# A change to a kernel

A Trainium2 kernel in raw Bass. Each change is traced through the code before it is run; then its result is given, and at the end why.

## The inputs

From the reference program:

~~~python
kernel_name = 'mk_adaln_attn_ffn_d2_seqx_r8_71c9fd'
~~~

The reference program's inputs, by name, type and shape:

~~~text
x: float32 [64, 32, 512]
itok_B_78_3631: int32 [64]
itok_B_0_4: int32 [64]
itok_B_6_15: int32 [64]
itok_B_0_7: int32 [64]
L0_cond_log_dt: float32 [32]
L0_cond_C: float32 [32, 64, 2]
L0_cond_log_A_real: float32 [32, 64]
L0_cond_A_imag: float32 [32, 64]
L0_cond_D: float32 [32]
L0_attn_wq: float32 [512, 6144]
L0_attn_wkv: float32 [512, 8256]
L0_attn_wo: float32 [4096, 512]
L0_cond2_weight: float32 [512, 512]
L0_cond2_bias: float32 [512]
L0_cond2_lora_A: float32 [5, 512, 32]
L0_cond2_lora_B: float32 [512, 32]
L0_ffn_w_gate: float32 [8, 170, 64]
L0_ffn_w_up: float32 [8, 170, 64]
L0_ffn_w_down: float32 [8, 64, 170]
L1_cond_base_weight: float32 [512, 512]
L1_cond_base_bias: float32 [512]
L1_cond_lora_A_w: float32 [32, 16, 512]
L1_cond_lora_B_w: float32 [32, 512, 16]
L1_attn_bv_q: float32 [4, 128]
L1_attn_bv_k: float32 [4, 128]
L1_attn_bv_v: float32 [4, 128]
L1_cond2_W: float32 [512, 512]
L1_cond2_Wr: float32 [8, 512]
L1_cond2_A: float32 [8, 16, 512]
L1_cond2_B: float32 [8, 512, 16]
L1_ffn_W_base: float32 [512, 512]
L1_ffn_b_base: float32 [512]
L1_ffn_W_router: float32 [8, 512]
L1_ffn_b_router: float32 [8]
L1_ffn_lora_A: float32 [8, 512, 16]
L1_ffn_lora_B: float32 [8, 16, 512]
~~~

## The kernel

This version passes the check below. Parts that the changes do not touch are left out, as marked.

~~~python
from contextlib import ExitStack
import numpy as np
import concourse.bass as bass
from concourse import mybir
F32 = mybir.dt.float32
F32R = mybir.dt.float32r
I32 = mybir.dt.int32
U32 = mybir.dt.uint32
ACT = mybir.ActivationFunctionType
ALU = mybir.AluOpType
AX_X = mybir.AxisListType.X
P = 128
BATCH, SEQ, DIM = 64, 32, 512
TOK = BATCH * SEQ
KC = DIM // P
TT = 512
NT = TOK // TT
# ... lines 18 to 29 left out
HID = OCT * OH
HT = -(-HID // P)
HTP = -(-HT // NT) * NT
TERN_DOWN = HTP // NT * DIM // 2
TERN = [(0, HID), (HID, HID), (2 * HID, TERN_DOWN), (2 * HID + TERN_DOWN, TERN_DOWN)]
# ... lines 35 to 62 left out
def constant_table():
# ... lines 64 to 77 left out
    fields = {
# ... lines 79 to 81 left out
        "feature": P * np.arange(KC)[None] + (P - 1 - p)[:, None],
# ... lines 83 to 108 left out
def build_program(nc, t):
    _, CONST = constant_table()
    ctx = ExitStack()
    with ctx:
# ... lines 113 to 124 left out
        def const(name):
            a, b = CONST[name]
            return consts[:, a:b]
# ... lines 128 to 147 left out
        s4d_and_convolution(nc, t, sb, sem, const, consts, resid, psum, kernel_rows, kept, later, y_hi, y_lo, wraw, raw_loaded)
        attention(nc, t, sb, sem, const, mm3, resid, psum, kept, y_hi, y_lo, wraw, raw_loaded)
        attn.close()
        later["ranks_raw"], later["ranks"] = overlaid(ctx, "ranks", [P, 4, TT])
        octonion_ffn(nc, t, sb, sem, overlaid, const, mm3, resid, psum, kept_raw, kept, later)
        layer_one(nc, t, sb, sem, const, mm3, resid, psum, kept_raw, kept, later)
def wait_apart(engine, semaphore, value, passed):
    engine.wait_ge(semaphore, value)
    engine.sem_inc(passed, 1)
def chained(engine, semaphore):
    n = [0]
    def then(ins):
        n[0] += 1
        ins.then_inc(semaphore, 1)
        engine.wait_ge(semaphore, n[0])
    def tt(out, a, b, op):
        then(engine.tensor_tensor(out, a, b, op))
    def ts(out, a, s1, s2, op0, op1=None):
        then(engine.tensor_scalar(out, a, s1, s2, op0, *(() if op1 is None else (op1,))))
    def stt(out, a, s, b, op0, op1):
        then(engine.scalar_tensor_tensor(out=out, in0=a, scalar=s, in1=b, op0=op0, op1=op1))
    return then, tt, ts, stt
def exp_minus_1(then, tt, ts, stt, engine, x, em1, two_k, tmp):
    t0, t1, t2 = tmp
    ts(t0, x, 1.4426950408889634, MAGIC, ALU.mult, ALU.add)
    ts(t0, t0, MAGIC, None, ALU.subtract)
    stt(t1, t0, -LN2_HI, x, ALU.mult, ALU.add)
    stt(t1, t0, -LN2_LO, t1, ALU.mult, ALU.add)
    ts(t0, t0, 127.0, 8388608.0, ALU.add, ALU.mult)
    then(engine.tensor_copy(two_k.bitcast(I32), t0))
    ts(t2, t1, 1 / 40320.0, 1 / 5040.0, ALU.mult, ALU.add)
# ... lines 179 to 182 left out
    ts(t0, two_k, 1.0, None, ALU.subtract)
    tt(em1, t2, t0, ALU.add)
def s4d_and_convolution(nc, t, sb, sem, const, consts, resid, psum, kernel_rows, kept, later, y_hi, y_lo, wraw,
                        raw_loaded):
    ctx = ExitStack()
    with ctx:
# ... lines 189 to 191 left out
        PB, NCB = TT // (KC * BATCH), 4
# ... lines 193 to 198 left out
        lensi = sb(ctx, "lensi", [P, BATCH], I32)
        lens = sb(ctx, "lens", [P, BATCH])
        mask = sb(ctx, "mask", [P, KC, BATCH])
# ... lines 202 to 206 left out
        skip = sb(ctx, "skip", [LI, SEQ * LJ])
# ... lines 208 to 210 left out
        prm_in, params_in, x_in, const_in = (sem(ctx, n) for n in ("prm_in", "params_in", "x_in", "const_in"))
        step, pool_step = sem(ctx, "s4d_step"), sem(ctx, "pool_step")
        small_ready, ct_ready = sem(ctx, "small_ready"), sem(ctx, "ct_ready")
        trig_ready, trig_done = sem(ctx, "trig_ready"), sem(ctx, "trig_done")
        mag_ready, mag_done = sem(ctx, "mag_ready"), sem(ctx, "mag_done")
        factors_ready, kernels_done = sem(ctx, "factors_ready"), sem(ctx, "kernels_done")
# ... lines 217 to 220 left out
        conv_done, bank_free = sem(ctx, "conv_done"), sem(ctx, "bank_free")
# ... lines 222 to 231 left out
        def low_part(it, k, s):
            at = bass.ds(it * (PB * NCB) + (k * PB + s), 1)
# ... lines 234 to 237 left out
        def _(sp):
            sp.dma_start(prm[:], t["s4d"]).then_inc(prm_in, 16)
            sp.dma_start(consts[:], t["consts"]).then_inc(const_in, 16)
            sp.dma_start(skip[:], t["skip"]).then_inc(params_in, 16)
            sp.dma_start(lensi[:], t["lengths"]).then_inc(params_in, 16)
# ... lines 243 to 273 left out
            store_rows(1)
            load_four(HALF // NB - 1)
            sp.wait_ge(rows_stored, 48)
            with sp.Fori(HALF // NB, SEQ // NB) as it:
                load_four(it)
        @block.vector
        def _(dve):
            then, tt, ts, stt = chained(dve, step)
            def per_lag(a, n):
                return a.unsqueeze(2).broadcast_to([P, a.shape[1], n])
            def per_position(a, n=HALF):
                return a.unsqueeze(1).broadcast_to([P, n, a.shape[1]])
            dve.wait_ge(prm_in, 16)
            logs = prm[:, 0:2, :].rearrange("p a h -> p (a h)")
            exp_minus_1(then, tt, ts, stt, dve, logs, sk[:, 0, :], sk[:, 1, :], [sk[:, i, :] for i in (2, 3, 4)])
            ts(sk[:, 0, :], sk[:, 0, :], 1.0, None, ALU.add)
            stt(da, ar, -1.0, dt, ALU.mult, ALU.mult)
            dve.sem_inc(small_ready, 1)
            tt(db, ai, dt, ALU.mult)
            ang, turn = sk[:, 7, :], sk[:, 2, :]
            then(dve.tensor_copy(ang[:, 0:SEQ], db))
            ts(ang[:, SEQ:], db, 0.5, None, ALU.mult)
            ts(turn, ang, 0.15915494309189535, MAGIC, ALU.mult, ALU.add)
            ts(turn, turn, MAGIC, None, ALU.subtract)
            for part in TWO_PI:
                stt(ang, turn, -part, ang, ALU.mult, ALU.add)
            ts(ang, ang, PI_IN, -PI_IN, ALU.min, ALU.max)
            dve.sem_inc(small_ready, 1)
            dve.wait_ge(const_in, 16)
            tt(mag[:], per_lag(da, LI + LJ), per_position(const("lags")[:, LI:], SEQ), ALU.mult)
            dve.sem_inc(mag_ready, 1)
            tt(sk[:, 3, 0:SEQ], ar, ar, ALU.mult)
            tt(sk[:, 4, 0:SEQ], ai, ai, ALU.mult)
            tt(sk[:, 3, 0:SEQ], sk[:, 3, 0:SEQ], sk[:, 4, 0:SEQ], ALU.add)
            then(dve.reciprocal(inv, sk[:, 3, 0:SEQ]))
            dve.sem_inc(small_ready, 1)
            def tables(half, between=None):
                part = slice(half * HALF, (half + 1) * HALF)
                th, tn = theta[:, part, :], turns[:, part, :]
                tt(th, per_lag(db[:, part], NW), per_position(const("lags")), ALU.mult)
                stt(tn, th, 0.15915494309189535, per_position(const("turns")), ALU.mult, ALU.add)
                if between:
                    between()
                ts(tn, tn, MAGIC, MAGIC, ALU.add, ALU.subtract)
                for p in TWO_PI:
                    stt(th, tn, -p, th, ALU.mult, ALU.add)
                tt(th, th, per_position(const("angles")), ALU.add)
                ts(th, th, PI_IN, -PI_IN, ALU.min, ALU.max)
                dve.sem_inc(trig_ready, 1)
            def factors(half):
                part = slice(half * HALF, (half + 1) * HALF)
                dve.wait_ge(trig_done, half + 2)
                tt(right[:, part, :], theta[:, part, 2 * LI:], mag[:, part, LI:], ALU.mult)
                dve.wait_ge(ct_ready, 1)
                lf, tn = left[:, part, :], turns[:, part, 0:LI]
                tt(lf, theta[:, part, 0:LI], per_lag(ctr[:, part], LI), ALU.mult)
                tt(tn, theta[:, part, LI:2 * LI], per_lag(cti[:, part], LI), ALU.mult)
                tt(lf, lf, tn, ALU.add)
                tt(lf, lf, mag[:, part, 0:LI], ALU.mult)
                dve.sem_inc(factors_ready, 1)
            def kernels(half):
                dve.wait_ge(kernels_done, half + 1)
                cols = slice(half * HALF * LJ, (half + 1) * HALF * LJ)
                tt(rows[:, cols], psum[0:LI, 5 + half, :], skip[:, cols], ALU.add)
                dve.sem_inc(rows_ready, 1)
            def mask_turn(it):
                for k in range(NCB):
                    dve.wait_ge(conv_done, it * NCB + (k + 1))
                    dve.wait_ge(ymask_free, it * NCB + (k + 1))
                    dve.tensor_tensor(ymask[:, k % 2, :].rearrange("p (s n) -> p s n", s=PB),
                                      psum[:, k, :].rearrange("p (s n) -> p s n", s=PB),
                                      mask[:].rearrange("p c b -> p (c b)").unsqueeze(1)
                                      .broadcast_to([P, PB, KC * BATCH]), ALU.mult).then_inc(masked, 1)
                    dve.wait_ge(masked, it * NCB + (k + 1))
                    dve.sem_inc(bank_free, 1)
                    if k:
                        second_low(it, k - 1)
                second_low(it, NCB - 1)
            def second_low(it, k):
                dve.wait_ge(y_hi_done, it * (PB * NCB) + (k * PB + PB))
# ... lines 354 to 368 stand in the diff
            then(dve.tensor_reduce(ffn[:, 4:7], base, AX_X, ALU.add, apply_absolute_value=True))
            stt(l1[:, 32:44], l1[:, 20:32], -1.0, l1[:, 20:32], ALU.mult, ALU.max)
            dve.sem_inc(sums_ready, 1)
            ts(l1[:, 44:56], l1[:, 20:32], 0.0, 2.0, ALU.is_ge, ALU.mult)
            ts(l1[:, 44:56], l1[:, 44:56], 1.0, None, ALU.subtract)
            then(dve.tensor_copy(ids[:], ids_i[:]))
            for k in range(2):
                ts(later["label_mask"][:, k, :], ids[:, 0:BATCH], const("labeler")[:, k:k + 1], 0.5, ALU.is_equal, ALU.mult)
            rows_f = ids[:, BATCH:BATCH + BATCH // ABATCH]
            ts(rows_f, rows_f, 0.0, ADA - 1.0, ALU.max, ALU.min)
            ts(rows_f, rows_f, float(AR), const("adapter_rank"), ALU.mult, ALU.add)
            then(dve.tensor_copy(later["rows"][:], rows_f))
            lang = later["lang"][:]
            tt(lang, ids[:, BATCH + BATCH // ABATCH:].unsqueeze(2).broadcast_to([P, TOK // P, NE]),
               const("iota").unsqueeze(1).broadcast_to([P, TOK // P, NE]), ALU.is_equal)
            ts(lang, lang, 5.0, None, ALU.mult)
            with dve.Fori(1, SEQ // (PB * NCB) - 1) as it:
                mask_turn(it)
            dve.wait_ge(sums_done, 2)
            ts(ffn[:, 10:13], psum[:, 4, 0:3], 1.0 / float(OCT * OH * OD), None, ALU.mult)
            ts(ffn[:, 13:16], ffn[:, 10:13], 0.5, None, ALU.mult)
            ts(ffn[:, 16:19], ffn[:, 10:13], -0.5, None, ALU.mult)
            stt(l1[:, 32:44], psum[:, 4, 4:16], 1.0 / P, l1[:, 44:56], ALU.mult, ALU.mult)
            tt(l1[:, 8:12], l1[:, 32:36], l1[:, 36:40], ALU.mult)
            then(dve.tensor_copy(l1[:, 12:16], l1[:, 40:44]))
            mask_turn(SEQ // (PB * NCB) - 1)
        @block.scalar
        def _(act):
            act.wait_ge(small_ready, 2)
            act.activation(sk[:, 8, :], sk[:, 7, :], ACT.Sin).then_inc(trig_done, 1)
            act.wait_ge(mag_ready, 1)
            act.activation(mag[:], mag[:], ACT.Exp).then_inc(mag_done, 1)
            def sines(half):
                part = slice(half * HALF, (half + 1) * HALF)
                act.wait_ge(trig_ready, half + 1)
                act.activation(theta[:, part, :], theta[:, part, :], ACT.Sin).then_inc(trig_done, 1)
            sines(0)
            for p in range(NT):
                act.wait_ge(raw_loaded[p], 16)
                at = slice(p * PIECE, (p + 1) * PIECE)
                act.activation(kept[:, 0, at], wraw[:, at], ACT.Copy).then_inc(w0_hi_done, 1)
            sines(1)
            with act.Fori(0, SEQ // (PB * NCB)) as it:
                for k in range(NCB):
                    act.wait_ge(masked, it * NCB + (k + 1))
                    for s in range(PB):
                        dst = y_hi[:].rearrange("p c (b s) -> p c b s", s=SEQ)[:, :, :, bass.ds(it * (PB * NCB) + (k * PB + s), 1)]
                        act.activation(dst.rearrange("p c b s -> p c (b s)"), ymask[:, k % 2, s * KC * BATCH:(s + 1) * KC * BATCH]
                                       .rearrange("p (c b) -> p c b", c=KC), ACT.Copy).then_inc(y_hi_done, 1)
        @block.gpsimd
        def _(pool):
            then, tt, ts, _ = chained(pool, pool_step)
            def stt(out, a, scalar, other, op0, op1):
                ts(b, a, scalar, None, op0)
                tt(out, b, other, op1)
            pool.wait_ge(small_ready, 1)
            em1, vers, e1r, e1i, cosb, ur, ui, a, b = (sk[:, i, 0:SEQ] for i in range(9, 18))
            exp_minus_1(then, tt, ts, stt, pool, da, em1, vers, [e1r, e1i, cosb])
            pool.wait_ge(trig_done, 1)
            s1, s2 = sk[:, 8, 0:SEQ], sk[:, 8, SEQ:]
            tt(vers, s2, s2, ALU.mult)
            ts(vers, vers, -2.0, None, ALU.mult)
            ts(cosb, vers, 1.0, None, ALU.add)
            tt(e1r, em1, cosb, ALU.mult)
            tt(e1r, e1r, vers, ALU.add)
            ts(e1i, em1, 1.0, None, ALU.add)
            tt(e1i, e1i, s1, ALU.mult)
            tt(ur, cr, e1r, ALU.mult)
            tt(a, ci, e1i, ALU.mult)
            tt(ur, ur, a, ALU.subtract)
            tt(ui, cr, e1i, ALU.mult)
            tt(a, ci, e1r, ALU.mult)
            tt(ui, ui, a, ALU.add)
            pool.wait_ge(small_ready, 3)
            tt(a, ui, ai, ALU.mult)
            tt(b, ur, ar, ALU.mult)
            tt(a, a, b, ALU.subtract)
            tt(a, a, inv, ALU.mult)
            ts(ctr, a, 2.0, None, ALU.mult)
            tt(a, ur, ai, ALU.mult)
# ... lines 449 to 451 left out
            ts(cti, a, -2.0, None, ALU.mult)
            pool.sem_inc(ct_ready, 1)
# ... lines 454 to 457 left out
            pool.sem_inc(ymask_free, 2)
            with pool.Fori(0, SEQ // (PB * NCB)) as it:
                for k in range(NCB):
                    pool.wait_ge(y_hi_done, it * (PB * NCB) + (k * PB + PB - 1))
                    pool.tensor_tensor(*low_part(it, k, 0), ALU.subtract).then_inc(ymask_free, 1)
        @block.tensor
        def _(pe):
            def kernels(half):
                pe.wait_ge(factors_ready, half + 1)
                for h in range(HALF):
                    mm = pe.matmul(psum[0:LI, 5 + half, h * LJ:(h + 1) * LJ], left[:, half * HALF + h, :],
                                   right[:, half * HALF + h, :], start=True, stop=True)
                mm.then_inc(kernels_done, 1)
            def convolve(it):
                for k in range(NCB):
                    pe.wait_ge(bank_free, it * NCB + (k + 1))
                    for s in range(PB):
                        h = k * PB + s
                        pe.wait_ge(hankel_in[h % NB], it * (16 * PB * NCB // NB) + 16 * (h // NB + 1))
                        for d in range(KC):
                            n = KC - d
                            u = resid[:].rearrange("p c (b s) -> p c b s", s=SEQ)[:, 0:n, :, bass.ds(it * (PB * NCB) + h, 1)]
# ... lines 480 to 485 left out
            kernels(0)
            pe.wait_ge(x_in, 16 * KC)
            convolve(0)
            kernels(1)
            with pe.Fori(1, SEQ // (PB * NCB) - 1) as it:
                convolve(it)
            pe.wait_ge(sums_ready, 1)
            pe.matmul(psum[:, 4, 0:3], const("ones"), ffn[:, 4:7], start=True, stop=True).then_inc(sums_done, 1)
            pe.matmul(psum[:, 4, 4:16], const("ones"), l1[:, 32:44], start=True, stop=True).then_inc(sums_done, 1)
            convolve(SEQ // (PB * NCB) - 1)
def attention(nc, t, sb, sem, const, mm3, resid, psum, kept, y_hi, y_lo, wraw, raw_loaded):
# ... lines 497 to 500 left out
    with ctx:
# ... lines 502 to 537 left out
        def _(pool):
            pool.memset(w_hi[1][:, OOFF:].bitcast(F32), 0.0).then_inc(out_cleared, 1)
            pool.memset(w_lo[1][:, OOFF:].bitcast(F32), 0.0).then_inc(out_cleared, 1)
            pool.sem_inc(lo_split, NT)
# ... lines 542 to 550 left out
        def _(act):
# ... lines 552 to 572 left out
            act.sem_inc(hi_split, NT)
            act.sem_inc(proj_free, 3)
# ... lines 575 to 580 left out
        def _(dve):
# ... lines 582 to 592 left out
            def softmax(S):
                n = [0]
                def then(ins):
                    n[0] += 1
                    ins.then_inc(soft_step, 1)
                    dve.wait_ge(soft_step, S * NSOFT + n[0])
                dve.wait_ge(scores_done, S + 1)
                blocks = psum[:, 3:5, :].rearrange("p a (s n) -> p (a s) n", n=P)
                for b in range(P // SEQ):
                    q = slice(b * SEQ, (b + 1) * SEQ)
                    ins = dve.scalar_tensor_tensor(
                        out=sc[q, :, :], in0=blocks[q, :, b * SEQ:(b + 1) * SEQ], scalar=SCALE0,
                        in1=const("causal_add")[q, :].unsqueeze(1).broadcast_to([SEQ, NBK, SEQ]),
# ... lines 606 to 622 left out
            dve.sem_inc(tail_free, 3)
            dve.wait_ge(cleared, 2)
            dve.sem_inc(prob_ready, 1)
# ... lines 626 to 705 left out
def octonion_ffn(nc, t, sb, sem, overlaid, const, mm3, resid, psum, kept_raw, kept, later):
    ctx = ExitStack()
    with ctx:
# ... lines 709 to 724 left out
        tern_in = [sem(ctx, f"tern_in{i}") for i in range(len(TERN))]
        tern_step, tern_ready, signed = sem(ctx, "tern_step"), sem(ctx, "tern_ready"), sem(ctx, "signed")
# ... lines 727 to 731 left out
            sem(ctx, n) for n in ("up_done", "gate_done", "hid_done", "h_hi_done", "h_ready"))
        down_done, down_free = sem(ctx, "down_done"), sem(ctx, "down_free")
        raw_in = sem(ctx, "l1_raw_in")
        passed = sem(ctx, "ffn_passed")
        A_OFF, B_OFF = KC * DIM, KC * DIM + KC * LAB * LR
        LINKS = 2 * len(TERN)
        def c2(off, n=P):
            return c2_hi[:, off:off + n], c2_lo[:, off:off + n]
        def piece(k):
            return work[:, TERN[k][0]:TERN[k][0] + TERN[k][1]]
        def tern_dst(k, tile, up, down):
            if k < 2:
                return up[:, k, bass.ds(tile, 1), :].rearrange("p c n -> p (c n)")
            w = TERN[k][1]
            return down[:, bass.ds(tile * (2 * w) + (k - 2) * w, w)]
        def cols(a, c, tile):
            return a[:, c, bass.ds(tile * TT, TT)]
        s_gate, s_up, s_down = small[:, 10:11], small[:, 11:12], small[:, 12:13]
        with nc.Block() as block:
            @block.sync
            def _(sp):
                def load(tile, k):
                    a, w = TERN[k]
                    sp.dma_start(piece(k), t["oct_w"][bass.ds(tile, 1), :, a:a + w].rearrange("g p n -> (g p) n")
                                 ).then_inc(tern_in[k], 16)
                for k in range(len(TERN)):
                    load(0, k)
                with sp.Fori(1, NT) as tile:
                    for k in range(len(TERN)):
                        sp.wait_ge(tern_ready, tile * len(TERN) + (k + 1 - len(TERN)))
                        load(tile, k)
                sp.wait_ge(z_done, NT * KC)
                raw = kept_raw[:].rearrange("p a n -> p (a n)")
                for a, b in L1_PIECES:
                    sp.dma_start(raw[:, a:b], t["l1_w"][:, a:b]).then_inc(raw_in, 16)
                sp.wait_ge(raw_in, 16 * len(L1_PIECES))
            @block.scalar
            def _(act):
                def x_high(tile):
                    for c in range(KC):
                        wait_apart(act, x_used, tile * KC + (c + 1), passed)
                        act.activation(x_hi[:, c, :], cols(resid, c, tile), ACT.Copy).then_inc(x_hi_done, 1)
                def z_high(tile, c):
                    if c == 0:
                        wait_apart(act, up_done, tile * HT, passed)
                    act.activation(z_hi[:, c, :], cols(zf, c, tile), ACT.Copy).then_inc(z_hi_done, 1)
                def ranks_high(tile):
                    act.wait_ge(masked, tile * 3 + 3)
                    act.activation(rank_hi, rank, ACT.Copy).then_inc(rank_hi_done, 1)
                def save_z(tile):
                    for m in range(KC):
                        wait_apart(act, z_done, tile * KC + (m + 1), passed)
                        act.activation(cols(zf, m, tile), psum[:, 4 + m, :], ACT.Identity,
                                       bias=small[:, m:m + 1]).then_inc(z_saved, 1)
                def hidden(tile, last):
                    for h in range(HT):
                        r = min(P, HID - h * P)
                        act.wait_ge(up_done, tile * HT + (h + 1))
                        act.activation(gate[0:r, h % 2, :], psum[0:r, 2 * (h % 2), :], ACT.Silu,
                                       scale=s_gate[0:r, :]).then_inc(gate_done, 1)
                        if h == HT - 1 and not last:
                            z_high(tile + 1, 0)
                        act.wait_ge(hid_done, tile * HT + (h + 1))
                        act.activation(h_hi[0:r, h % 3, :], hid[0:r, h % 3, :], ACT.Copy).then_inc(h_hi_done, 1)
                    if not last:
                        for c in range(1, KC):
                            z_high(tile + 1, c)
                act.sem_inc(z_saved, KC)
                x_high(0)
                with act.Fori(0, NT - 1) as tile:
                    ranks_high(tile)
                    x_high(tile + 1)
                    save_z(tile)
                ranks_high(NT - 1)
                act.wait_ge(x_used, KC * (NT + 1))
                for c in range(KC):
                    act.activation(z_hi[:, c, :], zf[:, c, 0:TT], ACT.Copy).then_inc(z_hi_done, 1)
                save_z(NT - 1)
                with act.Fori(0, NT - 1) as tile:
                    hidden(tile, False)
# ... lines 812 to 819 stand in the diff
                def z_low(tile, c):
                    dve.wait_ge(z_hi_done, tile * KC + (c + 1))
                    dve.tensor_tensor(cols(z, c, tile), cols(zf, c, tile), z_hi[:, c, :].bitcast(F32),
                                      ALU.subtract).then_inc(z_ready, 1)
                for i in range(2):
                    dve.tensor_copy(fifth_a.rearrange("p (c a r) -> p c a r", c=KC, a=2)[:, :, i, :],
                                    kept[:, i, A_OFF:B_OFF].bitcast(F32).rearrange("p (c r) -> p c r", c=KC)[:, :, P:]
                                    ).then_inc(fifth_ready, 1)
                x_low(0)
                def ternary(tile, k):
                    w = min(k, 2)
                    dve.wait_ge(tern_in[k], tile * 16 + 16)
                    dst = tern_dst(k, tile, up_raw, down_raw)
                    dve.tensor_scalar(dst, piece(k), small[:, 13 + w:14 + w], None, ALU.is_gt).then_inc(tern_step, 1)
                    dve.wait_ge(tern_step, tile * LINKS + (2 * k + 1))
                    dve.scalar_tensor_tensor(out=dst, in0=piece(k), scalar=small[:, 16 + w:17 + w], in1=dst,
                                             op0=ALU.is_lt, op1=ALU.subtract).then_inc(tern_step, 1)
                    dve.wait_ge(tern_step, tile * LINKS + (2 * k + 2))
                    dve.sem_inc(tern_ready, 1)
                def mask_ranks(tile):
                    def mine(k, rows):
                        return label_mask[0:rows, k, bass.ds(tile * BPT, BPT)].unsqueeze(2).broadcast_to([rows, BPT, SEQ])
                    for k, dst, rows in ((0, rank, P), (1, fifth, 2 * LR)):
                        dve.wait_ge(rank_done, tile * 2 + (k + 1))
                        dve.tensor_tensor(dst.rearrange("p (b s) -> p b s", s=SEQ),
                                          psum[0:rows, k, :].rearrange("p (b s) -> p b s", s=SEQ), mine(k, rows),
                                          ALU.mult).then_inc(masked, 1)
                    dve.wait_ge(masked, tile * 3 + 2)
                    dve.tensor_tensor(rank[0:2 * LR, :], rank[0:2 * LR, :], fifth, ALU.add).then_inc(masked, 1)
                    dve.wait_ge(rank_hi_done, tile + 1)
                    dve.tensor_tensor(rank_lo, rank, rank_hi.bitcast(F32), ALU.subtract).then_inc(rank_ready, 1)
                def hidden(tile, last):
                    for h in range(HT):
                        r = min(P, HID - h * P)
                        dve.wait_ge(gate_done, tile * HT + (h + 1))
                        dve.scalar_tensor_tensor(out=hid[0:r, h % 3, :], in0=psum[0:r, 2 * (h % 2) + 1, :],
                                                 scalar=s_up[0:r, :], in1=gate[0:r, h % 2, :],
                                                 op0=ALU.mult, op1=ALU.mult).then_inc(hid_done, 1)
                        dve.wait_ge(h_hi_done, tile * HT + (h + 1))
                        dve.tensor_tensor(h_lo[0:r, h % 3, :], hid[0:r, h % 3, :], h_hi[0:r, h % 3, :].bitcast(F32),
                                          ALU.subtract).then_inc(h_ready, 1)
                    if not last:
                        for c in range(KC):
                            z_low(tile + 1, c)
                    for m in range(KC):
                        dve.wait_ge(down_done, tile * KC + (m + 1))
                        part = cols(resid, m, tile)
                        dve.scalar_tensor_tensor(out=part, in0=psum[:, 4 + m, :], scalar=s_down, in1=part,
# ... lines 868 to 876 stand in the diff
                for c in range(KC):
                    z_low(0, c)
                dve.sem_inc(down_free, KC)
                with dve.Fori(0, NT - 1) as tile:
                    hidden(tile, False)
                hidden(NT - 1, True)
            @block.gpsimd
            def _(pool):
                with pool.Fori(0, NT) as tile:
                    for k in range(len(TERN)):
                        pool.wait_ge(tern_ready, tile * len(TERN) + (k + 1))
                        w = TERN[k][1]
                        src, dst = tern_dst(k, tile, up_raw, down_raw), tern_dst(k, tile, up, down)
                        if k < 2:
                            run, sign = OH, const("sign_up")[:, bass.ds(tile * OCT, OCT)]
                        else:
                            run, sign = OD, const("sign_down")[:, bass.ds(tile * (2 * w // OD) + (k - 2) * (w // OD), w // OD)]
                        pool.tensor_tensor(dst.rearrange("p (k o) -> p k o", o=run),
                                           src.rearrange("p (k o) -> p k o", o=run),
                                           sign.unsqueeze(2).broadcast_to([P, w // run, run]), ALU.mult).then_inc(signed, 1)
                pool.wait_ge(z_done, NT * KC)
                gather_adapters(pool, t, later, 0)
            @block.tensor
            def _(pe):
                pe.sem_inc(x_used, KC)
                pe.wait_ge(fifth_ready, 2)
                with pe.Fori(0, NT) as tile:
                    for c in range(KC):
                        pe.wait_ge(x_ready, tile * KC + (c + 1))
                        x = x_hi[:, c, :], x_lo[:, c, :]
                        mm = mm3(pe, psum[:, 0, :], c2(A_OFF + c * LAB * LR), x, c == 0, c == KC - 1)
                        if c == KC - 1:
                            mm.then_inc(rank_done, 1)
                        for i in range(2):
                            mm = pe.matmul(psum[0:2 * LR, 1, :], fifth_a[:, c * 2 * LR:(c + 1) * 2 * LR], x[i],
                                           start=(c == 0 and i == 0), stop=(c == KC - 1 and i == 1))
                        if c == KC - 1:
                            mm.then_inc(rank_done, 1)
                    for c in range(KC):
                        x = x_hi[:, c, :], x_lo[:, c, :]
                        for m in range(KC):
                            if c == 0:
                                pe.wait_ge(z_saved, tile * KC + (m + 1))
                            mm = mm3(pe, psum[:, 4 + m, :], c2(c * DIM + m * P), x, c == 0, False)
                        mm.then_inc(x_used, 1)
# ... lines 922 to 928 stand in the diff
                        if h >= 2:
                            pe.wait_ge(hid_done, tile * HT + (h - 1))
                        for c in range(KC):
                            if h == 0:
                                pe.wait_ge(z_ready, tile * KC + (c + 1))
                            for w in range(2):
                                out = psum[0:r, 2 * (h % 2) + w, :]
                                wt = up[:, w, c, h * P:h * P + r]
                                pe.matmul(out, wt, z_hi[:, c, :], start=(c == 0), stop=False)
                                mm = pe.matmul(out, wt, cols(z, c, tile), start=False, stop=(c == KC - 1))
                        mm.then_inc(up_done, 1)
                    def down_product(h):
                        r = min(P, HID - h * P)
# ... lines 942 to 947 stand in the diff
                            wt = down[0:r, h * DIM + m * P:h * DIM + (m + 1) * P]
                            pe.matmul(psum[:, 4 + m, :], wt, h_hi[0:r, h % 3, :], start=(h == 0), stop=False)
                            mm = pe.matmul(psum[:, 4 + m, :], wt, h_lo[0:r, h % 3, :], start=False, stop=(h == HT - 1))
                            if h == HT - 1:
                                mm.then_inc(down_done, 1)
                    gate_up(0)
                    gate_up(1)
                    for h in range(2, HT):
                        gate_up(h)
                        down_product(h - 2)
                    down_product(HT - 2)
                    down_product(HT - 1)
def layer_one(nc, t, sb, sem, const, mm3, resid, psum, kept_raw, kept, later):
    NM = 2
    ctx = ExitStack()
    with ctx:
        w_raw = kept_raw[:].rearrange("p a n -> p (a n)")
        w_lo = kept[:].rearrange("p a n -> p (a n)")
        w_hi = sb(ctx, "w1_hi", [P, L1_COLS], F32R)
        x_hi, x_lo = (sb(ctx, n, [P, KC, TT], F32R) for n in ("x1_hi", "x1_lo"))
        r_hi, r_lo = (sb(ctx, n, [P, TT], F32R) for n in ("r_hi", "r_lo"))
        wide = sb(ctx, "wide", [P, KC, TT])
        misc = sb(ctx, "misc", [P, 2, TT])
        rank, gate_T = misc[:, 0, :], misc[:, 1, :]
        bound, tok, att = (sb(ctx, n, [P, KC, TT]) for n in ("bound", "tok", "att"))
        logit_rows = sb(ctx, "logit_rows", [2 * NE, TT])
        routers = sb(ctx, "routers", [P, NM, KC, 2, NE], F32R)
        a_raw, b_raw = later["ranks_raw"][:, 0:AGROUPS, :], later["ranks_raw"][:, AGROUPS:, :]
        a_hi, a_lo, b_hi, b_lo = (sb(ctx, n, [P, AGROUPS, DIM], F32R) for n in ("a_hi", "a_lo", "b_hi", "b_lo"))
        small, lang = later["l1"], later["lang"]
        gat = sb(ctx, "gat", [P, 12, SUBS * NE])
        gat_i = sb(ctx, "gat_i", [P, SUBS * NE], U32)
        spread = sb(ctx, "spread", [P, SUBS, NE, ER])
        l1_hi_done, l1_ready, prep_step = sem(ctx, "l1_hi_done"), sem(ctx, "l1_ready"), sem(ctx, "prep_step")
        l1_pool_ready = sem(ctx, "l1_pool_ready")
        gathered = later["gathered"]
        a_turned, a_hi_done, a_ready = sem(ctx, "a_turned"), sem(ctx, "a_hi_done"), sem(ctx, "a_ready")
        b_hi_done, b_ready = sem(ctx, "b_hi_done"), sem(ctx, "b_ready")
        x_used, x0_ready = sem(ctx, "x1_used"), sem(ctx, "x0_ready")
        x_hi_done, x_ready = sem(ctx, "x1_hi_done"), sem(ctx, "x1_ready")
        rank_done, rank_masked = sem(ctx, "rank1_done"), sem(ctx, "rank_masked")
        r_hi_done, r_ready = sem(ctx, "r_hi_done"), sem(ctx, "r_ready")
        base_done, wide_done, bound_done = sem(ctx, "base_done"), sem(ctx, "wide_done"), sem(ctx, "bound_done")
        wide_free = sem(ctx, "wide_free")
        rows_done, rows_saved = sem(ctx, "rows_done"), sem(ctx, "rows_saved")
        turned, tok_done, s_done, sig_done, att_done = (
            sem(ctx, n) for n in ("turned", "tok_done", "s_done", "sig_done", "att_done"))
        pv_done, resid_done = sem(ctx, "pv1_done"), sem(ctx, "resid_done")
        logits_done, gate_step, e_done = sem(ctx, "logits_done"), sem(ctx, "gate_step"), sem(ctx, "e_done")
        spread_done, gateT_done, gateT_copied = sem(ctx, "spread_done"), sem(ctx, "gateT_done"), sem(ctx, "gateT_copied")
        h_done, gated, g_hi_done, g_ready = (sem(ctx, n) for n in ("h_done", "gated", "g_hi_done", "g_ready"))
        moe_done, c_hi_done, c_ready = sem(ctx, "moe_done"), sem(ctx, "c_hi_done"), sem(ctx, "c_ready")
        out_ready, out_stored = sem(ctx, "out_ready"), sem(ctx, "out_stored")
        act_passed, dve_passed = sem(ctx, "act_passed"), sem(ctx, "dve_passed")
        pe_passed = sem(ctx, "pe_passed")
        def wt(block, off, n=P):
            a = L1_AT[block] + off
            return w_hi[:, a:a + n], w_lo[:, a:a + n]
        def mine(tile, m):
            return resid[:, m, bass.ds(tile * TT, TT)]
        NG, NS = 19, 21
        with nc.Block() as block:
            @block.sync
            def _(sp):
                sp.sem_inc(wide_free, 1)
                with sp.Fori(0, NT) as tile:
                    for m in range(KC):
                        sp.wait_ge(out_ready, tile * KC + (KC + m + 1))
                        sp.dma_start(t["out"][m * P:(m + 1) * P, bass.ds(tile * TT, TT)], wide[:, m, :]).then_inc(out_stored, 16)
                    sp.wait_ge(out_stored, tile * (16 * KC) + 16 * KC)
                    sp.sem_inc(wide_free, 1)
            @block.gpsimd
            def _(pool):
                def low_parts(tile):
                    for c in range(KC):
                        pool.wait_ge(x_hi_done, tile * 2 * KC + (c + 1))
                        pool.tensor_tensor(x_lo[:, c, :], mine(tile, c), x_hi[:, c, :].bitcast(F32),
                                           ALU.subtract).then_inc(x0_ready, 1)
                    pool.wait_ge(b_hi_done, tile + 1)
                    pool.tensor_tensor(b_lo[:], b_raw, b_hi[:].bitcast(F32), ALU.subtract).then_inc(b_ready, 1)
# ... lines 1028 to 1098 left out
            def _(dve):
                def gate_chain(tile, first):
                    k = [0]
                    def then(*several):
                        for ins in several:
                            k[0] += 1
                            ins.then_inc(gate_step, 1)
                        dve.wait_ge(gate_step, tile * (NG + NS) + (first + k[0]))
# ... lines 1107 to 1115 left out
                def top2_gates(tile):
# ... lines 1117 to 1122 left out
                    dve.sem_inc(dve_passed, 1)
                    then(*[dve.max(top[:, s, :], lg[:, s, :]) for s in range(SUBS)])
                    dve.sem_inc(dve_passed, 1)
# ... lines 1126 to 1132 left out
                    tt(then, hot, row(const("iota")), per(g(6)[:, :, 0]), ALU.is_equal)
                    tt(then, gates, hot, per(w1), ALU.mult)
                    tt(then, hot, row(const("iota")), per(g(6)[:, :, 1]), ALU.is_equal)
# ... lines 1136 to 1139 left out
                def sparsemax_gates(tile):
# ... lines 1141 to 1146 left out
                    dve.sem_inc(dve_passed, 1)
# ... lines 1148 to 1153 left out
                    tt(then, alt, srt, row(const("count")), ALU.mult)
                    then(dve.scalar_tensor_tensor(out=sup, in0=alt, scalar=1.0, in1=cum, op0=ALU.add, op1=ALU.is_gt))
                    kz, ts_, tau = gat[:, 2, 0:SUBS], gat[:, 2, SUBS:2 * SUBS], gat[:, 3, 0:SUBS]
                    then(dve.tensor_reduce(kz, sup, AX_X, ALU.add))
                    tt(then, alt, row(const("count")), per(kz), ALU.is_equal)
# ... lines 1159 to 1165 left out
                def mask_att(dve, tile, m):
                    dve.wait_ge(sig_done, tile * KC + (m + 1))
                    dve.tensor_tensor(att[:, m, :].rearrange("p (s n) -> p s n", n=P),
                                      att[:, m, :].rearrange("p (s n) -> p s n", n=P),
                                      const("causal_mul").unsqueeze(1).broadcast_to([P, SUBS, P]),
# ... lines 1171 to 1175 left out
                def x_low(tile, m):
                    dve.wait_ge(x_hi_done, tile * 2 * KC + (KC + m + 1))
                    dve.tensor_tensor(x_lo[:, m, :], mine(tile, m), x_hi[:, m, :].bitcast(F32),
                                      ALU.subtract).then_inc(x_ready, 1)
                dve.sem_inc(out_ready, KC)
# ... lines 1181 to 1186 left out
                def adapter_ranks(tile):
# ... lines 1188 to 1192 left out
                    dve.tensor_tensor(rank.rearrange("p (b s) -> p b s", s=SEQ),
                                      psum[:, 2, :].rearrange("p (b s) -> p b s", s=SEQ),
                                      const("own_batch").unsqueeze(2).broadcast_to([P, BPT, SEQ]),
# ... lines 1196 to 1198 left out
                with dve.Fori(0, NT) as tile:
# ... lines 1200 to 1208 left out
                    for m in range(1, KC):
                        add_attention(tile, m)
                        x_low(tile, m - 1)
                    x_low(tile, KC - 1)
# ... lines 1213 to 1236 left out
            def _(pe):
                def xs(c):
                    return x_hi[:, c, :], x_lo[:, c, :]
                pe.sem_inc(x_used, KC)
                with pe.Fori(0, NT) as tile:
# ... lines 1242 to 1250 left out
                    for g in range(AGROUPS):
                        for c in range(KC):
                            tr = pe.transpose(psum[:, g, c * P:(c + 1) * P], a_raw[:, g, c * P:(c + 1) * P], const("ident"))
# ... lines 1254 to 1274 left out
                    def turn_and_score(m):
# ... lines 1276 to 1279 left out
                        for i in range(SUBS):
                            tr = pe.transpose(psum[:, m % 2, i * P:(i + 1) * P], wide[:, m, i * P:(i + 1) * P], const("ident"))
# ... lines 1282 to 1300 left out
                    for layer, (W, A, B) in enumerate((("W2", "A2", "B2"), ("Wf", "Af", "Bf"))):
# ... lines 1302 to 1324 left out
                        for i in range(SUBS):
                            at = (layer * SUBS + i) * 2 * NE
                            tr = pe.transpose(psum[:, 0, at:at + 2 * NE], logit_rows[:, i * P:(i + 1) * P],
                                              const("ident")[0:2 * NE, 0:2 * NE])
# ... lines 1329 to 1331 left out
                        for i in range(SUBS):
                            tr = pe.transpose(psum[:, 2, i * P:(i + 1) * P], spread[:, i, :, :].rearrange("p e r -> p (e r)"),
                                              const("ident"))
# ... lines 1335 to 1339 left out
def kernel(**inputs):
# ... lines 1341 to 1344 left out
    def chunks(w, width=None):
# ... lines 1346 to 1356 left out
    skip = np.zeros((LI, SEQ, LJ), f32)
# ... lines 1358 to 1372 left out
    c2_w = np.concatenate([chunks(a["L0_cond2_weight"].T), chunks(lora_a), lora_b,
# ... lines 1374 to 1386 left out
    blocks = {
        "Wc": chunks(a["L1_cond_base_weight"].T),
        "W2": chunks(a["L1_cond2_W"].T), "Wf": chunks(a["L1_ffn_W_base"].T),
        "A2": chunks(a["L1_cond2_A"].reshape(NE * ER, DIM).T),
        "B2": a["L1_cond2_B"].transpose(0, 2, 1).reshape(NE * ER, DIM),
        "Af": chunks(a["L1_ffn_lora_A"].transpose(1, 0, 2).reshape(DIM, NE * ER)),
        "Bf": a["L1_ffn_lora_B"].reshape(NE * ER, DIM),
        "R2": chunks(a["L1_cond2_Wr"].T), "Rf": chunks(a["L1_ffn_W_router"].T),
# ... lines 1395 to 1416 left out
~~~

## The check

Each version is built for the chip and then run in the instruction-level simulator with its race detector on. The run must end, and the outputs must be finite and agree with the reference within bounds. A version can fail by a data race, a semaphore race, a deadlock, NaN or inf, wrong values, a read of memory that it has not written, or a refusal by the build. The simulator fills memory that was never written with NaN and refuses most reads of bytes that still belong to an earlier tile.

## Change 1, to the kernel above

~~~diff
--- before.py
+++ after.py
@@ -354,15 +354,15 @@
                 dve.tensor_tensor(*low_part(it, k, PB - 1), ALU.subtract).then_inc(y_lo_done, 1)
                 dve.wait_ge(y_lo_done, it * NCB + (k + 1))
             tables(0)
+            dve.wait_ge(mag_done, 1)
+            factors(0)
+            dve.sem_inc(bank_free, NCB)
             dve.wait_ge(params_in, 32)
+            tables(1, between=lambda: kernels(0))
+            factors(1)
             then(dve.tensor_copy(lens[:], lensi[:]))
             for c in range(KC):
                 ts(mask[:, c, :], lens[:], const("feature")[:, c:c + 1], None, ALU.is_gt)
-            dve.wait_ge(mag_done, 1)
-            factors(0)
-            dve.sem_inc(bank_free, NCB)
-            tables(1, between=lambda: kernels(0))
-            factors(1)
             mask_turn(0)
             kernels(1)
             dve.wait_ge(later_in, 16 * 5)
@@ -812,8 +812,8 @@
                 hidden(NT - 1, True)
             @block.vector
             def _(dve):
-                def x_low(tile):
-                    for c in range(KC):
+                def x_low(tile, chunks=range(KC)):
+                    for c in chunks:
                         dve.wait_ge(x_hi_done, tile * KC + (c + 1))
                         dve.tensor_tensor(x_lo[:, c, :], cols(resid, c, tile),
                                           x_hi[:, c, :].bitcast(F32), ALU.subtract).then_inc(x_ready, 1)
@@ -868,9 +868,11 @@
                                                  op0=ALU.mult, op1=ALU.add).then_inc(down_free, 1)
                 with dve.Fori(0, NT - 1) as tile:
                     mask_ranks(tile)
-                    for k in range(len(TERN)):
+                    for k in range(len(TERN) - 1):
                         ternary(tile, k)
-                    x_low(tile + 1)
+                    x_low(tile + 1, range(KC // 2))
+                    ternary(tile, len(TERN) - 1)
+                    x_low(tile + 1, range(KC // 2, KC))
                 mask_ranks(NT - 1)
                 for k in range(len(TERN)):
                     ternary(NT - 1, k)
@@ -922,7 +924,7 @@
                     pe.wait_ge(rank_ready, tile + 1)
                     for m in range(KC):
                         mm3(pe, psum[:, 4 + m, :], c2(B_OFF + m * P), (rank_hi, rank_lo), False, True).then_inc(z_done, 1)
-                pe.wait_ge(signed, NT * len(TERN))
+                pe.wait_ge(signed, NT * len(TERN) - 2)
                 with pe.Fori(0, NT) as tile:
                     def gate_up(h):
                         r = min(P, HID - h * P)
@@ -942,6 +944,7 @@
                         pe.wait_ge(h_ready, tile * HT + (h + 1))
                         if h == 0:
                             pe.wait_ge(z_saved, KC * (NT + 1))
+                            pe.wait_ge(signed, NT * len(TERN))
                         for m in range(KC):
                             if h == 0:
                                 pe.wait_ge(down_free, tile * KC + (m + 1))
~~~

### Trace

1. The hunks in order.
- S4D vector queue: `lens`, `mask` and the `"feature"` constant are now used after `factors(1)`. `mag_done`, `factors(0)` and `bank_free` move ahead of them. `params_in` stays, now between `bank_free` and `tables(1)`.
- FFN vector queue: `x_low` takes a list of chunks (`x_hi_done`, `x_ready`, `x_lo`).
- FFN vector loop: order becomes ternary 0, 1, 2, then x_low chunks 0, 1, then ternary 3, then x_low chunks 2, 3 (`tern_in`, `tern_step`, `tern_ready`).
- Tensor queue: the `signed` wait before `gate_up` drops from NT*4 to NT*4-2.
- Tensor queue: `down_product` at h == 0 gains `pe.wait_ge(signed, NT * len(TERN))`.
TOK = 2048, TT = 512, NT = 4, KC = 4, len(TERN) = 4, so the numbers are 16 and 14.

2. Is `skip` still loaded before its first read? `kernels(0)` runs as `between` of `tables(1)` and reads `skip[:, cols]`. The two transfers on `params_in` are `skip` and `lensi`, 16 each. `dve.wait_ge(params_in, 32)` is the full sum and stands before `tables(1, ...)`. Both loads have landed. `factors(0)`, now before this wait, reads `theta`, `mag`, `ctr`, `cti` and `turns`, none of which `params_in` covers.

3. Is `mask` ready at its first use? The first reader is `mask_turn(0)`, which follows the `ts(mask[:, c, :], ...)` lines in the same queue. The Trainium skill's VectorE page warns that same-engine read-after-write needs a semaphore. Each `ts` goes through `chained`, which increments `step` and waits for its own count n[0], so all four chunks are complete. `lens` is copied through `then`, also waited. `const("feature")` is covered by `dve.wait_ge(const_in, 16)`, earlier in the queue.

4. Do the `step` counts survive the reorder? n[0] grows in Python as the code is traced, so every increment and its wait number renumber together. The printed waits on the other engines do not use `step`.

5. Can the earlier `bank_free` or `factors(0)` close a cycle or expose a bank? `factors(0)` waits `trig_done` 2: the scalar queue gives 1 after `small_ready` 2 and the second in `sines(0)` after `trig_ready` 1, which `tables(0)` has given. Then `ct_ready` 1 comes from the Pool queue, which needs `small_ready` 3 and `trig_done` 1, all earlier. `bank_free` += 4 admits `convolve(0)` to psum banks 0 to 3. The S4D vector queue touches those banks only in `mask_turn`, behind `conv_done`. `kernels(0)` reads bank 5, which the tensor queue filled before `convolve(0)`; `kernels_done` 1 guards it. `convolve(0)` does not write bank 5. `factors(1)` waits `trig_done` 3 from `sines(1)`, which needs `trig_ready` 2 from `tables(1)`, placed before. The mask work delays only `mask_turn(0)`.

6. FFN vector loop at tile 0. `mask_ranks(0)`; ternary k=0, 1, 2 waits `tern_in[k]` 16 and `tern_step` 1 to 6, leaving `tern_ready` = 3. Then x_low(1, 0..1) waits `x_hi_done` 5 and 6. Then ternary 3 waits `tern_step` 7, 8 and gives `tern_ready` 4. Then x_low(1, 2..3) waits `x_hi_done` 7, 8. The increments still come in the order 1 to 4, so the sync queue's `tile * 4 + (k - 3)` means what it did: tile 1, k=0 waits 1, k=3 waits 4. Tile 2, the last trip, has `tern_step` 16+1 to 16+8 and `x_hi_done` 13 to 16. The tail `ternary(NT - 1, k)` begins at 24. No trip is skipped.

7. Could x_low before ternary 3 deadlock? `x_hi_done` 5 needs `x_used` 5, meaning the initial 4 plus chunk 0 of tile 0 on the tensor queue. That needs `x_ready` 1..4 (from `x_low(0)`), and `z_saved` 1..4 (`act.sem_inc(z_saved, KC)`). On tile 1 the latter becomes `z_saved` 5..8 from `save_z(0)`, after `z_done`, after `rank_ready` 1 from `mask_ranks(0)`. The scalar queue reaches `x_high(1)` after `ranks_high(0)`, fed by `masked` 3. Nothing in that chain waits for ternary 3, `tern_ready` or `signed`.

8. Is overwriting `x_lo[:, c]` safe? The tensor queue reads chunk c of tile 0 in the rank products, then in the `c2` products whose last matmul increments `x_used`. The TensorE page states that matmuls complete in program order. `x_high` waits for that count before `x_hi_done`, and x_low waits for `x_hi_done`. The path holds separately for each chunk, so splitting the range loses nothing.

9. What does `signed` >= 14 guarantee? Pool increments once per (tile, k): tiles 0 to 2 give 12, tile 3 k=0 gives 13, k=1 gives 14. The GPSIMD page warns that cores overlap successive instructions, but completion needs all eight cores, and each core takes its instructions in order, so 14 means the fourteenth product is complete. `gate_up` reads `up[:, w, c, ...]`, written only for k < 2, whose last piece is number 14. Every `up` tile c=0..3 is signed.

10. What else did the 16 order? Outstanding are Pool's two products on `down_raw`/`down` for tile 3. Between them and the next full wait, the new activity is `gate_up` writing banks 0 to 3, the scalar writes of `gate` and `h_hi`, and the vector writes of `hid` and `h_lo`. Would one of these buffers share bytes with `down_raw` or `work`? `gate_up(0)` also needs `z_ready`, given by `z_low(0, c)`, after the vector queue has waited for all sixteen ternary results. So the reads of `work` are over. Whether anything overlays `down_raw` is in left-out lines 709 to 724; the names suggest one `overlaid` pair with `down`, which must live on throughout. No printed line shows an alias.

11. The first read of `down`: `down_product(0)` for tile 0 comes after `gate_up(2)`. At h == 0 it waits `signed` 16 before the m loop, so all reads with h=0, and later h in queue order, follow Pool's last product. In tiles 1 to 3 the same wait is already met. Pool reaches 16 from `tern_ready` 16 alone, before its `z_done` wait, so there is no cycle. The only increments of `signed` come from one queue, so no mix of different increments can meet either value.

12. PSUM overlap of `gate_up` with the ranks phase: `mask_ranks(3)` read banks 0 and 1, and it precedes `z_low(0)` on the vector queue with its completions waited (`masked` counts). `z_ready` therefore orders the first `start=True` in bank 0 behind it.

13. Weighing. Values are unchanged by every move. The riskiest new access is `gate_up` reading `up` while Pool still signs `down`, and the matching read of `down`. The first is closed by `pe.wait_ge(signed, NT * len(TERN) - 2)` with k order 0..3, the second by the new wait of 16. What remains is an unseen overlay of a hidden buffer on the down weights. The forecast is that the version should pass.

Verdict before the run: it passes the check (chance of passing: 91 in 100).

### Result

The version passed the check.

## Why change 1 passed

A near version failed with a data race:

~~~text
RaceCondition: Single-core race (core 0)
READ(skip) without proper synchronization with prior op WRITE(skip) that updates params_in to 16, but this READ only waited on params_in >= 0. The prior op is SDMA packets on HWDGE queue of SP (qSPDynamicHW) engines 0,1,2,3,4,5,6,7,8,9,10,11,12,13,14,15 (#2 on engine 0).
Prior Instruction I-54 :  SP DMACopy out=[dt.float32@skip_set:[[1024, 16], [1, 1024]]] in=[dt.float32@in_skip_set:[[1024, 16], [1, 1024]]] queue=qSPDynamicHW mode=Copy oob_is_err=True cce_op=AluOpType.bypass single_packet=False ant_dge_precooked=True  update:S[params_in]+=16
[cut]
~~~

From that version to this one:

~~~diff
--- before.py
+++ after.py
@@ -358,7 +358,7 @@
             factors(0)
             dve.sem_inc(bank_free, NCB)
+            dve.wait_ge(params_in, 32)
             tables(1, between=lambda: kernels(0))
             factors(1)
-            dve.wait_ge(params_in, 32)
             then(dve.tensor_copy(lens[:], lensi[:]))
             for c in range(KC):
~~~

The easiest place to break is the vector queue's first read of `skip`. `tables(1, between=lambda: kernels(0))` calls `kernels(0)`, whose `tt(rows[:, cols], psum[0:LI, 5 + half, :], skip[:, cols], ALU.add)` reads what `sp.dma_start(skip[:], t["skip"]).then_inc(params_in, 16)` wrote. Change 1 moves the `lens` and `mask` work below `factors(1)`, and the `params_in` wait could have gone down with it, since `lensi` uses the same semaphore. Here `dve.wait_ge(params_in, 32)` stands before `tables(1, ...)`. Two transfers of 16 make 32, so both have landed.

The near version had that same line after `factors(1)`. Its message reports `READ(skip)` against the DMA write I-54, "only waited on params_in >= 0". The reading instruction is not named in the printed part, but of the printed reads of `skip` only the add in `kernels(0)` stands before that wait. The rule comes from the message and the DMA page: only the full completion count shows that the data landed.

The relaxed `signed` wait holds as well. Pool signs k = 0 and 1 of the last tile as numbers 13 and 14, so 14 covers all of `up`, and the added wait of 16 stands before the first read of `down`.

On a chip. No chip run of this version is shown, and a pass in the simulator leaves that open.

The trace in hindsight. The forecast was right. Step 2 decided it: it names `kernels(0)` as the reader of `skip` and closes it with the full sum 32 before `tables(1, ...)`. Step 9 gives the count 12 + 2 = 14 for `up`, and step 11 closes `down` with 16.

Step 9 is true in "Every `up` tile c=0..3 is signed": the third index of `up` is written as `bass.ds(tile, 1)`, 0 to 3, and read as `c`; with KC and NT both 4 the set is the same.

Steps 10 and 13 left a possible overlay on the down weights to left-out lines; the pass settles that for the checker. Step 5 places the matmuls of `kernels(0)` correctly, before `convolve(0)`.

To carry over. When work is moved below other calls on a queue, list every buffer that its semaphore wait covers, and keep the wait ahead of the first reader of each, including readers inside a callback such as `between`.
